# A change to a kernel

A Trainium2 kernel in raw Bass. Each change is traced through the code before it is run; then its result is given, and at the end why.

## The inputs

From the reference program:

~~~python
kernel_name = 'mk_gnn_preln_d1_gnn_r8_7db78e'
~~~

The reference program's inputs, by name, type and shape:

~~~text
x: float32 [6250, 64]
src: int32 [200000]
dst: int32 [200000]
edge_attr_64: float32 [200000, 64]
L0_gnn_Wq: float32 [3, 64, 64]
L0_gnn_bq: float32 [3, 64]
L0_gnn_Wk: float32 [3, 64, 64]
L0_gnn_bk: float32 [3, 64]
L0_gnn_Wv: float32 [3, 64, 64]
L0_gnn_bv: float32 [3, 64]
L0_gnn_We: float32 [3, 64, 64]
L0_gnn_Ws: float32 [3, 64, 64]
L0_gnn_bs: float32 [3, 64]
L0_gnn_ln_gamma: float32 [2, 64]
L0_gnn_ln_beta: float32 [2, 64]
~~~

## The kernel

This version passes the check below. Parts that the changes do not touch are left out, as marked.

~~~python
from contextlib import ExitStack
import numpy as np
import concourse.bass as bass
from concourse import mybir
F32 = mybir.dt.float32
I32 = mybir.dt.int32
ALU = mybir.AluOpType
ACT = mybir.ActivationFunctionType
AX = mybir.AxisListType.X
N, E, D, LAYERS = 6250, 200000, 64, 3
P = 128
EPS = 1e-5
BLOCKS = -(-N // P)
NPAD = BLOCKS * P
TILES = 4
C = TILES * P
LOG_C = C.bit_length() - 1
SLOTS = 4
STEPS = -(-(E // C + BLOCKS) // SLOTS) * SLOTS
ROUNDS = STEPS // SLOTS
SAMPLE = 32
EPAD = P * BLOCKS * SAMPLE
FAR = 1 << 20
ZW = 2 * D + 1
HW = D + 2
NG = 7
GROUPS = BLOCKS // NG
LOW = -1e30
NORM_OPS, MEAN_OPS = 7, 1
LOWER = -1e35
assert EPAD >= E + C and GROUPS * NG == BLOCKS
def program(nc, x, ends, dst_rows, edge_attr, wq_t, w_keys, w_values, w_skip, gamma, beta, out):
    h_table = nc.dram_tensor("h_table", (NPAD, D), F32).ap()
    with ExitStack() as ctx:
        def sb(name, shape, dt=F32):
            return ctx.enter_context(nc.sbuf_tensor(name, shape, dt))
        def sem(name):
            return ctx.enter_context(nc.semaphore(name))
        iota_i = sb("iota_i", [P, STEPS], I32)
        iota_row = sb("iota_row", [P, STEPS])
        iota_pi = sb("iota_pi", [P, 1], I32)
        iota_p = sb("iota_p", [P, 1])
        ident = sb("ident", [P, P])
# ... lines 44 to 58 left out
        less_prev = sb("less_prev", [P, P])
        earlier = sb("earlier", [P, P])
        n_edges = sb("n_edges", [P, 1])
        n_i = sb("n_i", [P, 1], I32)
# ... lines 63 to 67 left out
        begun = sb("begun", [P, STEPS])
        is_later = sb("is_later", [P, P])
        at_f = sb("at_f", [1, STEPS])
        at_c = sb("at_c", [1, STEPS])
# ... lines 72 to 74 left out
        same = sb("same", [P, STEPS])
        cap = sb("cap", [P, STEPS])
        pair = sb("pair", [P, SLOTS, TILES * 2], I32)
        z = sb("z", [P, SLOTS, TILES, ZW])
        qq = sb("qq", [P, SLOTS, ZW])
        rel = sb("rel", [P, SLOTS, TILES])
        alpha = sb("alpha", [P, SLOTS, TILES])
        less_max = sb("less_max", [P, SLOTS, TILES])
        prob = sb("prob", [P, SLOTS, TILES])
        at_node = sb("at_node", [P, 2, C])
        barred = sb("barred", [P, 2, C])
        weigh = sb("weigh", [P, 2, TILES, P])
        scratch_z = sb("scratch_z", [P, TILES, ZW])
        scratch_c = sb("scratch_c", [P, C])
        max_before = sb("max_before", [P, SLOTS])
        max_step = sb("max_step", [P, SLOTS])
        max_now = sb("max_now", [P, SLOTS])
        max_fell = sb("max_fell", [P, SLOTS])
        rescale = sb("rescale", [P, SLOTS])
        total = sb("total", [P, SLOTS, ZW])
# ... lines 95 to 102 left out
        u_all = sb("u_all", [P, BLOCKS, ZW])
# ... lines 104 to 116 left out
        bank = [ctx.enter_context(nc.psum_tensor(f"bank{i}", [P, 512], F32)) for i in range(8)]
        dst_row, alpha_row = bank[0], bank[1]
        q_edge = [bank[2], bank[3]]
        sums = [bank[4], bank[5]]
        edge_max = bank[6]
        s_x, s_dst, s_w, s_norm, weights_in, s_iota = map(sem, (
            "s_x", "s_dst", "s_w", "s_norm", "weights_in", "s_iota"))
        prep_dve, prep_dve2, coarse_ready, pe_prep, row_ready, s_window = map(sem, (
            "prep_dve", "prep_dve2", "coarse_ready", "pe_prep", "row_ready", "s_window"))
        start_ready, n_steps_ready, base_ready, begun_ready, base_step_ready, s_table = map(sem, (
            "start_ready", "n_steps_ready", "base_ready", "begun_ready", "base_step_ready", "s_table"))
        rel_ready, dst_row_ready, at_node_ready, barred_ready, q_edge_ready, alpha_ready = map(sem, (
            "rel_ready", "dst_row_ready", "at_node_ready", "barred_ready", "q_edge_ready", "alpha_ready"))
        alpha_row_ready, max_before_ready, max_step_ready, max_now_ready, max_fell_ready, rescale_ready = map(sem, (
            "alpha_row_ready", "max_before_ready", "max_step_ready", "max_now_ready", "max_fell_ready", "rescale_ready"))
        edge_max_ready, less_max_ready, prob_ready, weigh_ready, sums_ready, total_ready = map(sem, (
            "edge_max_ready", "less_max_ready", "prob_ready", "weigh_ready", "sums_ready", "total_ready"))
        total_kept, norm_dve, variance_ready, deviation_ready, h_ready, h_stored = map(sem, (
            "total_kept", "norm_dve", "variance_ready", "deviation_ready", "h_ready", "h_stored"))
        wqk_done, wqk_ready, qt_done, qt_ready, qq_done, qq_ready = map(sem, (
            "wqk_done", "wqk_ready", "qt_done", "qt_ready", "qq_done", "qq_ready"))
        mean_dve, mean_ready, weights_ready, hx_g_ready, hx_h_ready, zt_done, zt_ready, ht_done, ht_ready = map(sem, (
            "mean_dve", "mean_ready", "weights_ready", "hx_g_ready", "hx_h_ready", "zt_done", "zt_ready", "ht_done", "ht_ready"))
        new_done, new_ready, last_dve, shifted_ready, exp_ready, sum_ready = map(sem, (
            "new_done", "new_ready", "last_dve", "shifted_ready", "exp_ready", "sum_ready"))
        log_ready, out_ready, s_out = map(sem, (
            "log_ready", "out_ready", "s_out"))
        pair_loaded = [sem(f"pair_loaded{u}") for u in range(SLOTS)]
        edge_loaded = [sem(f"edge_loaded{u}") for u in range(SLOTS)]
        h_loaded = [sem(f"h_loaded{u}") for u in range(SLOTS)]
        passed_sp, passed_pool, passed_dve, passed_pe = map(sem, ("passed_sp", "passed_pool", "passed_dve", "passed_pe"))
        block = ctx.enter_context(nc.Block())
        def node_view(t):
            return t.rearrange("(b p) d -> p b d", p=P)
        @block.sync
        def _(sp):
            sp.dma_start(dst_all[:, :], dst_rows.rearrange("(p k) c -> p (k c)", p=P)).then_inc(s_dst, 16)
            sp.dma_start(x_in[:, :, :], node_view(x)).then_inc(s_x, 16)
            def load_weights(l):
                sp.dma_start(wq_sb[:, :], wq_t[bass.ds(l, 1), :, :].rearrange("o a b -> (o a) b")).then_inc(weights_in, 16)
                sp.dma_start(wk_sb[:, :], w_keys[bass.ds(l, 1), :, :].rearrange("o a b -> (o a) b")).then_inc(weights_in, 16)
            def load_out_weights(l):
                sp.dma_start(wv_sb[:, :], w_values[bass.ds(l, 1), :, :].rearrange("o a b -> (o a) b")).then_inc(s_w, 16)
                sp.dma_start(ws_sb[:, :], w_skip[bass.ds(l, 1), :, :].rearrange("o a b -> (o a) b")).then_inc(s_w, 16)
            def load_norm(l):
                sp.dma_start(gamma_sb[:, :], gamma[bass.ds(l, 1), :].partition_broadcast(P)).then_inc(s_norm, 16)
                sp.dma_start(beta_sb[:, :], beta[bass.ds(l, 1), :].partition_broadcast(P)).then_inc(s_norm, 16)
            def store_h(l):
                sp.wait_ge(h_ready, l + 1)
                sp.dma_start(node_view(h_table), hx[:, :, 0:D]).then_inc(h_stored, 16)
                sp.wait_ge(qq_ready, (l + 1) * GROUPS)
                sp.sem_inc(passed_sp, 1)
                sp.wait_ge(h_stored, (l + 1) * 16)
                sp.sem_inc(passed_sp, 1)
            def load_step(s, u):
                at = sp.value_load(step_edge[0:1, bass.ds(s, 1)], min_val=0, max_val=E)
                b = sp.value_load(step_block[0:1, bass.ds(s, 1)], min_val=0, max_val=BLOCKS - 1)
                sp.dma_start(pair[:, u, :], ends[bass.ds(at, C), :].rearrange("(p k) o -> p (k o)", p=P))\
                    .then_inc(pair_loaded[u], 16)
                sp.dma_start(z[:, u, :, D:2 * D], edge_attr[bass.ds(at, C), :].rearrange("(p k) d -> p k d", p=P))\
                    .then_inc(edge_loaded[u], 16)
                sp.dma_start(qq[:, u, :], qq_all[:, bass.ds(b, 1), :].rearrange("p o d -> p (o d)"))\
                    .then_inc(edge_loaded[u], 16)
            def keep_total(l, s, u):
                b = sp.value_load(step_block[0:1, bass.ds(s, 1)], min_val=0, max_val=BLOCKS - 1)
                sp.wait_ge(total_ready, l * STEPS + s + 2)
                sp.dma_start(u_all[:, bass.ds(b, 1), :].rearrange("p o d -> p (o d)"), total[:, u, :])\
                    .then_inc(total_kept, 16)
            def edge_phase(l):
                for u in range(SLOTS):
                    load_step(u, u)
                with sp.Fori(0, ROUNDS - 1) as r:
                    for u in range(SLOTS):
                        s = r * SLOTS + u
                        keep_total(l, s, u)
                        load_step(s + SLOTS, u)
                        sp.wait_ge(total_kept, (l * STEPS + s + 1) * 16)
                        sp.sem_inc(passed_sp, 1)
                for u in range(SLOTS):
                    s = STEPS - SLOTS + u
                    keep_total(l, s, u)
                    sp.wait_ge(total_kept, (l * STEPS + s + 1) * 16)
                    sp.sem_inc(passed_sp, 1)
            load_weights(0)
            sp.wait_ge(s_table, 1)
# ... lines 202 to 218 left out
        def _(pool):
# ... lines 220 to 222 left out
            pool.indirect_dma_start(window[0:BLOCKS + 1, :], None, dst_rows[:, :],
                                    bass.IndirectOffsetOnAxis(ap=row_i[0:BLOCKS + 1, 0:1], axis=0)).then_inc(s_window, 16)
            with pool.Fori(0, LAYERS * ROUNDS) as g:
                for u in range(SLOTS):
                    pool.wait_ge(pair_loaded[u], (g + 1) * 16)
                    pool.sem_inc(passed_pool, 1)
                    for j in range(TILES):
                        pool.indirect_dma_start(z[:, u, j, 0:D], None, h_table[:, :],
                                                bass.IndirectOffsetOnAxis(ap=pair[:, u, 2 * j:2 * j + 1], axis=0))\
                            .then_inc(h_loaded[u], 16)
        def spread_over(t, n):
            return t.rearrange("p (b o) -> p b o", o=1).broadcast_to([t.shape[0], t.shape[1], n])
        def per_block(t):
            return t.rearrange("p (o d) -> p o d", o=1).broadcast_to([P, BLOCKS, t.shape[1]])
        @block.vector
        def _(dve):
            V = nc.vector
            def chain(name, base=0):
                n = [0]
                def step(instruction):
                    n[0] += 1
                    instruction.then_inc(name, 1)
                    dve.wait_ge(name, base + n[0])
                return step
            B1 = BLOCKS + 1
            did = chain(prep_dve)
            V.memset(z[:, :, :, 2 * D:ZW], 1.0)
            V.memset(hx[:, :, D:HW], 1.0)
            V.memset(total[:, :, :], 0.0).then_inc(total_ready, 1)
            V.memset(max_now[:, :], LOW).then_inc(max_now_ready, 1)
            V.memset(ones[:, :], 1.0)
# ... lines 254 to 287 left out
            V.scalar_tensor_tensor(base[0:BLOCKS, :], first_step[0:BLOCKS, :], -float(C), start_col[0:BLOCKS, :],
                                   ALU.mult, ALU.add).then_inc(base_ready, 1)
            V.tensor_scalar(begun[0:BLOCKS, :], iota_row[0:BLOCKS, :], first_step[0:BLOCKS, 0:1], None,
                            ALU.is_ge).then_inc(begun_ready, 1)
            dve.wait_ge(pe_prep, 4)
            V.tensor_copy(base_step[0:BLOCKS, :], bank[3][0:BLOCKS, 0:1]).then_inc(base_step_ready, 1)
            V.tensor_scalar(at_c[:, :], iota_row[0:1, :], float(C), None, ALU.mult).then_inc(prep_dve2, 1)
            dve.wait_ge(pe_prep, 5)
            dve.wait_ge(prep_dve2, 1)
            did(V.tensor_tensor(at_f[:, :], bank[4][0:1, 0:STEPS], at_c[:, :], ALU.add))
            did(V.tensor_scalar(at_c[:, :], at_f[:, :], float(E), None, ALU.min))
            V.tensor_copy(step_edge[:, :], at_c[:, :])
            dve.wait_ge(pe_prep, 6)
# ... lines 301 to 304 left out
            V.memset(cap[:, 0:1], LOWER)
            did(V.tensor_scalar(cap[:, 1:STEPS], same[:, 1:STEPS], -2 * LOWER, LOWER, ALU.mult, ALU.add))
            def norm(n, norms_done, src, finish):
                did = chain(norm_dve, norms_done)
                did(V.tensor_reduce(stat[:, :], src, AX, ALU.add))
                did(V.tensor_scalar(spread[:, :], stat[:, :], 1.0 / D, None, ALU.mult))
                did(V.tensor_tensor(work[:, :, :], src, spread_over(spread[:, :], D), ALU.subtract))
                did(V.tensor_tensor(new[:, :, :], work[:, :, :], work[:, :, :], ALU.mult))
                did(V.tensor_reduce(stat[:, :], new[:, :, :], AX, ALU.add))
                V.tensor_scalar(spread[:, :], stat[:, :], 1.0 / D, EPS, ALU.mult, ALU.add).then_inc(variance_ready, 1)
                dve.wait_ge(deviation_ready, n + 1)
                did(V.reciprocal(inverse[:, :], deviation[:, :]))
                did(V.tensor_tensor(work[:, :, :], work[:, :, :], spread_over(inverse[:, :], D), ALU.mult))
                finish(did)
            def finish_first(did):
                V.tensor_scalar(hx[:, :, 0:D], work[:, :, :], 0.0, None, ALU.max).then_inc(h_ready, 1)
# ... lines 321 to 334 left out
            def rel_of(l, r, s, u):
                dve.wait_ge(pair_loaded[u], (l * ROUNDS + r + 1) * 16)
                dst = pair[:, u, :].rearrange("p (j c) -> p j c", c=2)[:, :, 1]
                V.tensor_scalar(rel[:, u, :], dst, node_0[:, bass.ds(s, 1)], None, ALU.subtract).then_inc(rel_ready, 1)
            def at_node_of(l, s, u):
                dve.wait_ge(dst_row_ready, l * STEPS + s + 1)
                V.tensor_scalar(at_node[:, u % 2, :], dst_row[:, 0:C], iota_p[:, 0:1], None, ALU.is_equal)\
                    .then_inc(at_node_ready, 1)
            def alpha_of(l, r, s, u):
                dve.wait_ge(q_edge_ready, l * STEPS + s + 1)
                dve.wait_ge(edge_loaded[u], (l * ROUNDS + r + 1) * 32)
                dve.wait_ge(h_loaded[u], (l * ROUNDS + r + 1) * 16 * TILES)
                for j in range(TILES):
                    last = V.tensor_tensor_reduce(scratch_z[:, j, :], q_edge[j // 2][:, (j % 2) * 256:(j % 2) * 256 + ZW], z[:, u, j, :],
                                                  1.0, 0.0, ALU.mult, ALU.add, alpha[:, u, j:j + 1])
                last.then_inc(alpha_ready, 1)
            def step(l, r, s, u, ahead):
                g = l * STEPS + s
                before, v = (u - 1) % SLOTS, (u + 1) % SLOTS
                nr = r + (u + 1) // SLOTS
                if ahead:
                    rel_of(l, nr, s + 1, v)
                dve.wait_ge(max_now_ready, g + 1)
                V.tensor_scalar(max_before[:, u:u + 1], max_now[:, before:before + 1], cap[:, bass.ds(s, 1)], None, ALU.min)\
                    .then_inc(max_before_ready, 1)
                dve.wait_ge(alpha_row_ready, g + 1)
                dve.wait_ge(barred_ready, g + 1)
                dve.sem_inc(passed_dve, 1)
                V.tensor_tensor_reduce(scratch_c[:, :], alpha_row[:, 0:C], barred[:, u % 2, :], 1.0, LOW, ALU.add, ALU.max,
                                       max_step[:, u:u + 1]).then_inc(max_step_ready, 1)
                dve.wait_ge(max_before_ready, g + 1)
                dve.wait_ge(max_step_ready, g + 1)
                V.tensor_tensor(max_now[:, u:u + 1], max_before[:, u:u + 1], max_step[:, u:u + 1], ALU.max)\
                    .then_inc(max_now_ready, 1)
                if ahead:
                    at_node_of(l, s + 1, v)
                dve.wait_ge(max_now_ready, g + 2)
                V.tensor_tensor(max_fell[:, u:u + 1], max_before[:, u:u + 1], max_now[:, u:u + 1], ALU.subtract)\
                    .then_inc(max_fell_ready, 1)
                dve.wait_ge(edge_max_ready, g + 1)
                V.tensor_tensor(less_max[:, u, :], alpha[:, u, :], edge_max[:, 0:TILES], ALU.subtract)\
                    .then_inc(less_max_ready, 1)
                dve.wait_ge(prob_ready, g + 1)
                for j in range(TILES):
                    V.tensor_scalar(weigh[:, u % 2, j, :], iota_row[:, 0:P], rel[:, u, j:j + 1], prob[:, u, j:j + 1],
                                    ALU.is_equal, ALU.mult).then_inc(weigh_ready, 1)
                if ahead:
                    alpha_of(l, nr, s + 1, v)
                else:
                    dve.wait_ge(total_kept, (g - SLOTS + 1) * 16)
                dve.wait_ge(sums_ready, g + 1)
                dve.wait_ge(rescale_ready, g + 1)
                dve.wait_ge(total_ready, g + 1)
                V.scalar_tensor_tensor(total[:, u, :], total[:, before, :], rescale[:, u:u + 1], sums[u % 2][:, 0:ZW],
                                       ALU.mult, ALU.add).then_inc(total_ready, 1)
            def edge_phase(l):
                rel_of(l, 0, 0, 0)
                at_node_of(l, 0, 0)
                alpha_of(l, 0, 0, 0)
                with dve.Fori(0, ROUNDS - 1) as r:
                    for u in range(SLOTS):
                        step(l, r, r * SLOTS + u, u, True)
                for u in range(SLOTS):
                    step(l, ROUNDS - 1, STEPS - SLOTS + u, u, u < SLOTS - 1)
            def outputs(l):
                did = chain(mean_dve, l * MEAN_OPS)
                dve.wait_ge(total_kept, (l + 1) * STEPS * 16)
# ... lines 402 to 436 left out
        def _(act):
            A = nc.scalar
            def barred_of(g, u):
                act.wait_ge(at_node_ready, g + 1)
                A.activation(barred[:, u % 2, :], at_node[:, u % 2, :], ACT.Copy, bias=LOW, scale=-LOW)\
                    .then_inc(barred_ready, 1)
            def step(g, u, ahead):
                if ahead:
                    barred_of(g + 1, u + 1)
                act.wait_ge(max_fell_ready, g + 1)
                A.activation(rescale[:, u:u + 1], max_fell[:, u:u + 1], ACT.Exp).then_inc(rescale_ready, 1)
                act.wait_ge(less_max_ready, g + 1)
                A.activation(prob[:, u, :], less_max[:, u, :], ACT.Exp).then_inc(prob_ready, 1)
            def edge_phase(l):
                barred_of(l * STEPS, 0)
                with act.Fori(0, ROUNDS - 1) as r:
                    for u in range(SLOTS):
                        step(l * STEPS + r * SLOTS + u, u, True)
                for u in range(SLOTS):
                    step(l * STEPS + STEPS - SLOTS + u, u, u < SLOTS - 1)
            def make_qq(n):
                act.wait_ge(h_ready, n + 1)
                act.wait_ge(wqk_done, n + 1)
                A.activation(wqk[:, :], bank[7][0:D + 1, 0:ZW], ACT.Copy, scale=float(D) ** -0.5).then_inc(wqk_ready, 1)
                with act.Fori(0, GROUPS) as g:
                    A.activation(hx_g[:, :, 0:D + 1], hx[:, bass.ds(g * NG, NG), 0:D + 1], ACT.Copy).then_inc(hx_g_ready, 1)
                    act.wait_ge(qt_done, n * GROUPS + g + 1)
                    A.activation(ht[0:D + 1, 0:4, :], bank[0][0:D + 1, :].rearrange("p (i n) -> p i n", n=P), ACT.Copy)
                    A.activation(ht[0:D + 1, 4:NG, :], bank[1][0:D + 1, 0:(NG - 4) * P].rearrange("p (i n) -> p i n", n=P),
                                 ACT.Copy).then_inc(qt_ready, 1)
            def outputs(l):
                act.wait_ge(weights_ready, l + 1)
                with act.Fori(0, GROUPS) as g:
                    A.activation(hx_g[:, :, :], hx[:, bass.ds(g * NG, NG), :], ACT.Copy).then_inc(hx_h_ready, 1)
                    act.wait_ge(zt_done, l * GROUPS + g + 1)
                    A.activation(zt[:, 0:4, :], bank[0][:, :].rearrange("p (i n) -> p i n", n=P), ACT.Copy)
                    A.activation(zt[:, 4:NG, :], bank[1][:, 0:(NG - 4) * P].rearrange("p (i n) -> p i n", n=P),
                                 ACT.Copy).then_inc(zt_ready, 1)
                    act.wait_ge(new_done, l * GROUPS + g + 1)
                    A.activation(new[:, bass.ds(g * NG, NG), :], bank[4][:, 0:NG * D].rearrange("p (i d) -> p i d", d=D),
                                 ACT.Relu).then_inc(new_ready, 1)
            def norm(n):
                act.wait_ge(variance_ready, n + 1)
                A.activation(deviation[:, :], spread[:, :], ACT.Sqrt).then_inc(deviation_ready, 1)
# ... lines 481 to 494 left out
        def _(pe):
            T = nc.tensor
            B1 = BLOCKS + 1
            def product(out, left, right, start=True, stop=True):
                return T.matmul(out, left, right, start=start, stop=stop)
# ... lines 500 to 505 left out
            pe.wait_ge(base_ready, 1)
            product(bank[3][0:BLOCKS, 0:1], less_prev[0:BLOCKS, 0:BLOCKS], base[0:BLOCKS, :]).then_inc(pe_prep, 1)
            pe.wait_ge(base_step_ready, 1)
            pe.wait_ge(begun_ready, 1)
            product(bank[4][0:1, 0:STEPS], base_step[0:BLOCKS, :], begun[0:BLOCKS, :]).then_inc(pe_prep, 1)
            product(bank[5][:, 0:STEPS], is_later[0:BLOCKS, :], begun[0:BLOCKS, :]).then_inc(pe_prep, 1)
            def dst_row_of(g, u):
                pe.wait_ge(rel_ready, g + 1)
                for j in range(TILES):
                    last = T.transpose(dst_row[:, j * P:(j + 1) * P], rel[:, u, j:j + 1].broadcast_to([P, P]), ident[:, :])
                last.then_inc(dst_row_ready, 1)
            def q_edge_of(l, r, g, u):
                pe.wait_ge(at_node_ready, g + 1)
                pe.wait_ge(edge_loaded[u], (l * ROUNDS + r + 1) * 32)
                for j in range(TILES):
                    last = product(q_edge[j // 2][:, (j % 2) * 256:(j % 2) * 256 + ZW],
                                   at_node[:, u % 2, j * P:(j + 1) * P], qq[:, u, :])
                last.then_inc(q_edge_ready, 1)
            def step(l, r, s, u, ahead):
                g = l * STEPS + s
                v, nr = (u + 1) % SLOTS, r + (u + 1) // SLOTS
                pe.wait_ge(alpha_ready, g + 1)
                for j in range(TILES):
                    last = T.transpose(alpha_row[:, j * P:(j + 1) * P], alpha[:, u, j:j + 1].broadcast_to([P, P]), ident[:, :])
                last.then_inc(alpha_row_ready, 1)
                if ahead:
                    dst_row_of(g + 1, v)
                pe.wait_ge(max_now_ready, g + 2)
                for j in range(TILES):
                    last = product(edge_max[:, j:j + 1], at_node[:, u % 2, j * P:(j + 1) * P], max_now[:, u:u + 1])
                last.then_inc(edge_max_ready, 1)
                if ahead:
                    q_edge_of(l, nr, g + 1, v)
                for j in range(TILES):
                    pe.wait_ge(weigh_ready, g * TILES + j + 1)
                    last = product(sums[u % 2][:, 0:ZW], weigh[:, u % 2, j, :], z[:, u, j, :], j == 0, j == TILES - 1)
                last.then_inc(sums_ready, 1)
            def edge_phase(l):
                dst_row_of(l * STEPS, 0)
                q_edge_of(l, 0, l * STEPS, 0)
                with pe.Fori(0, ROUNDS - 1) as r:
                    for u in range(SLOTS):
                        step(l, r, r * SLOTS + u, u, True)
                for u in range(SLOTS):
                    step(l, ROUNDS - 1, STEPS - SLOTS + u, u, u < SLOTS - 1)
            def make_qq(n):
                pe.wait_ge(weights_in, (n + 1) * 32)
                product(bank[7][0:D + 1, 0:ZW], wq_sb[:, :], wk_sb[:, :]).then_inc(wqk_done, 1)
                pe.wait_ge(wqk_ready, n + 1)
                pe.sem_inc(passed_pe, 1)
                with pe.Fori(0, GROUPS) as g:
                    pe.wait_ge(hx_g_ready, n * GROUPS + g + 1)
                    for i in range(NG):
                        last = T.transpose(bank[i // 4][0:D + 1, (i % 4) * P:(i % 4 + 1) * P],
                                           hx_g[:, i, 0:D + 1], ident[:, :])
                    last.then_inc(qt_done, 1)
                    pe.wait_ge(qt_ready, n * GROUPS + g + 1)
                    for i in range(NG):
                        last = product(bank[2 + i // 3][:, (i % 3) * ZW:(i % 3 + 1) * ZW], ht[0:D + 1, i, :], wqk[:, :])
                    last.then_inc(qq_done, 1)
                    pe.wait_ge(qq_ready, n * GROUPS + g + 1)
# ... lines 567 to 594 left out
def kernel(x, src, dst, edge_attr_64, L0_gnn_Wq, L0_gnn_bq, L0_gnn_Wk, L0_gnn_bk, L0_gnn_Wv, L0_gnn_bv, L0_gnn_We,
# ... lines 596 to 599 left out
    src, dst, edge_attr = np.asarray(src), np.asarray(dst), np.asarray(edge_attr_64)
    wq, wk, wv, we, ws = map(np.asarray, (L0_gnn_Wq, L0_gnn_Wk, L0_gnn_Wv, L0_gnn_We, L0_gnn_Ws))
    bq, bk, bv, bs = (np.asarray(b)[:, None, :] for b in (L0_gnn_bq, L0_gnn_bk, L0_gnn_bv, L0_gnn_bs))
    def turned(a):
        return a.transpose(0, 2, 1)
# ... lines 605 to 619 left out
    args = [nc.dram_tensor(name, a.shape, mybir.dt.from_np(a.dtype), kind="ExternalInput").ap() for name, a in laid.items()]
    out = nc.dram_tensor("out_0", (N, D), F32, kind="ExternalOutput").ap()
# ... lines 622 to 624 left out
~~~

## The check

Each version is built for the chip and then run in the instruction-level simulator with its race detector on. The run must end, and the outputs must be finite and agree with the reference within bounds. A version can fail by a data race, a semaphore race, a deadlock, NaN or inf, wrong values, a read of memory that it has not written, or a refusal by the build. The simulator fills memory that was never written with NaN and refuses most reads of bytes that still belong to an earlier tile. The race detector takes semaphore waits and drains, with what follows from them, as order. Queue order serves between TensorE's matmuls and transposes, except in the row-tile case below; on another engine it does not order a compute instruction's write after an earlier compute instruction's read, whatever the distance. It also counts as data races, when nothing orders them, two engines on one PSUM bank and 32-partition quadrant, reads included; two matmuls from different row tiles of one tiling mode into one bank and quadrant; and two Pool instructions in which different Q7 cores both read or both write the same 16 partitions, the cores being counted from each operand's start partition. A wait on an engine's compute instruction covers its earlier compute instructions. Most reads of SBUF or PSUM bytes last written under another tensor's name are refused, padding included.

## Change 1, to the kernel above

~~~diff
--- before.py
+++ after.py
@@ -59,6 +59,8 @@
         less_prev = sb("less_prev", [P, P])
         earlier = sb("earlier", [P, P])
         n_edges = sb("n_edges", [P, 1])
+        end_col = sb("end_col", [P, 1])
+        end_step = sb("end_step", [P, 1])
         n_i = sb("n_i", [P, 1], I32)
         n_shifted = sb("n_shifted", [P, 1], I32)
         n_steps = sb("n_steps", [P, 1])
@@ -66,6 +68,11 @@
         base = sb("base", [P, 1])
         base_step = sb("base_step", [P, 1])
         begun = sb("begun", [P, STEPS])
+        left_f = sb("left_f", [1, STEPS])
+        left_i = sb("left_i", [1, STEPS], I32)
+        left_t = sb("left_t", [1, STEPS], I32)
+        left_n = sb("left_n", [1, STEPS])
+        step_tiles = sb("step_tiles", [1, STEPS], I32)
         is_later = sb("is_later", [P, P])
         at_f = sb("at_f", [1, STEPS])
         at_c = sb("at_c", [1, STEPS])
@@ -76,20 +83,19 @@
         cap = sb("cap", [P, STEPS])
         pair = sb("pair", [P, SLOTS, TILES * 2], I32)
         z = sb("z", [P, SLOTS, TILES, ZW])
+        instead = sb("instead", [1, SLOTS * TILES], I32)
         qq = sb("qq", [P, SLOTS, ZW])
         rel = sb("rel", [P, SLOTS, TILES])
         alpha = sb("alpha", [P, SLOTS, TILES])
-        less_max = sb("less_max", [P, SLOTS, TILES])
-        prob = sb("prob", [P, SLOTS, TILES])
         at_node = sb("at_node", [P, 2, C])
         barred = sb("barred", [P, 2, C])
+        masked = sb("masked", [P, 2, C])
+        prob_row = sb("prob_row", [P, 2, C])
         weigh = sb("weigh", [P, 2, TILES, P])
         scratch_z = sb("scratch_z", [P, TILES, ZW])
-        scratch_c = sb("scratch_c", [P, C])
-        max_before = sb("max_before", [P, SLOTS])
+        less_before = sb("less_before", [P, SLOTS])
         max_step = sb("max_step", [P, SLOTS])
-        max_now = sb("max_now", [P, SLOTS])
-        max_fell = sb("max_fell", [P, SLOTS])
+        less_now = sb("less_now", [P, SLOTS])
         rescale = sb("rescale", [P, SLOTS])
         total = sb("total", [P, SLOTS, ZW])
         x_in = sb("x_in", [P, BLOCKS, D])
@@ -117,30 +123,36 @@
         bank = [ctx.enter_context(nc.psum_tensor(f"bank{i}", [P, 512], F32)) for i in range(8)]
         dst_row, alpha_row = bank[0], bank[1]
         q_edge = [bank[2], bank[3]]
-        sums = [bank[4], bank[5]]
-        edge_max = bank[6]
-        s_x, s_dst, s_w, s_norm, weights_in, s_iota = map(sem, (
-            "s_x", "s_dst", "s_w", "s_norm", "weights_in", "s_iota"))
-        prep_dve, prep_dve2, coarse_ready, pe_prep, row_ready, s_window = map(sem, (
-            "prep_dve", "prep_dve2", "coarse_ready", "pe_prep", "row_ready", "s_window"))
-        start_ready, n_steps_ready, base_ready, begun_ready, base_step_ready, s_table = map(sem, (
-            "start_ready", "n_steps_ready", "base_ready", "begun_ready", "base_step_ready", "s_table"))
-        rel_ready, dst_row_ready, at_node_ready, barred_ready, q_edge_ready, alpha_ready = map(sem, (
-            "rel_ready", "dst_row_ready", "at_node_ready", "barred_ready", "q_edge_ready", "alpha_ready"))
-        alpha_row_ready, max_before_ready, max_step_ready, max_now_ready, max_fell_ready, rescale_ready = map(sem, (
-            "alpha_row_ready", "max_before_ready", "max_step_ready", "max_now_ready", "max_fell_ready", "rescale_ready"))
-        edge_max_ready, less_max_ready, prob_ready, weigh_ready, sums_ready, total_ready = map(sem, (
-            "edge_max_ready", "less_max_ready", "prob_ready", "weigh_ready", "sums_ready", "total_ready"))
-        total_kept, norm_dve, variance_ready, deviation_ready, h_ready, h_stored = map(sem, (
-            "total_kept", "norm_dve", "variance_ready", "deviation_ready", "h_ready", "h_stored"))
-        wqk_done, wqk_ready, qt_done, qt_ready, qq_done, qq_ready = map(sem, (
-            "wqk_done", "wqk_ready", "qt_done", "qt_ready", "qq_done", "qq_ready"))
-        mean_dve, mean_ready, weights_ready, hx_g_ready, hx_h_ready, zt_done, zt_ready, ht_done, ht_ready = map(sem, (
-            "mean_dve", "mean_ready", "weights_ready", "hx_g_ready", "hx_h_ready", "zt_done", "zt_ready", "ht_done", "ht_ready"))
-        new_done, new_ready, last_dve, shifted_ready, exp_ready, sum_ready = map(sem, (
-            "new_done", "new_ready", "last_dve", "shifted_ready", "exp_ready", "sum_ready"))
-        log_ready, out_ready, s_out = map(sem, (
-            "log_ready", "out_ready", "s_out"))
+        sums = bank[4]
+        weigh_t = bank[5]
+        s_x, s_dst, s_w, s_norm, weights_in = map(sem, (
+            "s_x", "s_dst", "s_w", "s_norm", "weights_in"))
+        s_iota, prep_dve, prep_dve2, coarse_ready, pe_prep = map(sem, (
+            "s_iota", "prep_dve", "prep_dve2", "coarse_ready", "pe_prep"))
+        row_ready, s_window, start_ready, n_steps_ready, base_ready = map(sem, (
+            "row_ready", "s_window", "start_ready", "n_steps_ready", "base_ready"))
+        begun_ready, base_step_ready, s_table, rel_ready, dst_row_ready = map(sem, (
+            "begun_ready", "base_step_ready", "s_table", "rel_ready", "dst_row_ready"))
+        at_node_ready, barred_ready, q_edge_ready, alpha_ready, alpha_row_ready = map(sem, (
+            "at_node_ready", "barred_ready", "q_edge_ready", "alpha_ready", "alpha_row_ready"))
+        max_step_ready, less_before_ready, less_now_ready, prob_row_ready, weigh_t_ready = map(sem, (
+            "max_step_ready", "less_before_ready", "less_now_ready", "prob_row_ready", "weigh_t_ready"))
+        tiles_ready, end_ready, end_step_ready, rescale_ready, weigh_ready = map(sem, (
+            "tiles_ready", "end_ready", "end_step_ready", "rescale_ready", "weigh_ready"))
+        sums_ready, total_ready, total_kept, norm_dve, variance_ready = map(sem, (
+            "sums_ready", "total_ready", "total_kept", "norm_dve", "variance_ready"))
+        deviation_ready, h_ready, h_stored, wqk_done, wqk_ready = map(sem, (
+            "deviation_ready", "h_ready", "h_stored", "wqk_done", "wqk_ready"))
+        qt_done, qt_ready, qq_done, qq_ready, mean_dve = map(sem, (
+            "qt_done", "qt_ready", "qq_done", "qq_ready", "mean_dve"))
+        mean_ready, weights_ready, hx_g_ready, hx_h_ready, zt_done = map(sem, (
+            "mean_ready", "weights_ready", "hx_g_ready", "hx_h_ready", "zt_done"))
+        zt_ready, ht_done, ht_ready, new_done, new_ready = map(sem, (
+            "zt_ready", "ht_done", "ht_ready", "new_done", "new_ready"))
+        last_dve, shifted_ready, exp_ready, sum_ready, log_ready = map(sem, (
+            "last_dve", "shifted_ready", "exp_ready", "sum_ready", "log_ready"))
+        out_ready, s_out = map(sem, (
+            "out_ready", "s_out"))
         pair_loaded = [sem(f"pair_loaded{u}") for u in range(SLOTS)]
         edge_loaded = [sem(f"edge_loaded{u}") for u in range(SLOTS)]
         h_loaded = [sem(f"h_loaded{u}") for u in range(SLOTS)]
@@ -171,15 +183,16 @@
             def load_step(s, u):
                 at = sp.value_load(step_edge[0:1, bass.ds(s, 1)], min_val=0, max_val=E)
                 b = sp.value_load(step_block[0:1, bass.ds(s, 1)], min_val=0, max_val=BLOCKS - 1)
-                sp.dma_start(pair[:, u, :], ends[bass.ds(at, C), :].rearrange("(p k) o -> p (k o)", p=P))\
+                sp.dma_start(pair[:, u, :].rearrange("p (k o) -> p k o", o=2), ends[bass.ds(at, C), :].rearrange("(k p) o -> p k o", p=P))\
                     .then_inc(pair_loaded[u], 16)
-                sp.dma_start(z[:, u, :, D:2 * D], edge_attr[bass.ds(at, C), :].rearrange("(p k) d -> p k d", p=P))\
+                sp.dma_start(z[:, u, :, D:2 * D], edge_attr[bass.ds(at, C), :].rearrange("(k p) d -> p k d", p=P))\
                     .then_inc(edge_loaded[u], 16)
                 sp.dma_start(qq[:, u, :], qq_all[:, bass.ds(b, 1), :].rearrange("p o d -> p (o d)"))\
                     .then_inc(edge_loaded[u], 16)
             def keep_total(l, s, u):
                 b = sp.value_load(step_block[0:1, bass.ds(s, 1)], min_val=0, max_val=BLOCKS - 1)
                 sp.wait_ge(total_ready, l * STEPS + s + 2)
+                sp.wait_ge(total_kept, (l * STEPS + s + SLOTS) * 16)
                 sp.dma_start(u_all[:, bass.ds(b, 1), :].rearrange("p o d -> p (o d)"), total[:, u, :])\
                     .then_inc(total_kept, 16)
             def edge_phase(l):
@@ -190,14 +203,13 @@
                         s = r * SLOTS + u
                         keep_total(l, s, u)
                         load_step(s + SLOTS, u)
-                        sp.wait_ge(total_kept, (l * STEPS + s + 1) * 16)
-                        sp.sem_inc(passed_sp, 1)
                 for u in range(SLOTS):
                     s = STEPS - SLOTS + u
                     keep_total(l, s, u)
-                    sp.wait_ge(total_kept, (l * STEPS + s + 1) * 16)
-                    sp.sem_inc(passed_sp, 1)
             load_weights(0)
+            sp.wait_ge(total_ready, 1)
+            for u in range(SLOTS):
+                sp.dma_start(u_all[:, u, :], total[:, u, :]).then_inc(total_kept, 16)
             sp.wait_ge(s_table, 1)
             store_h(0)
             with sp.Fori(0, LAYERS - 1) as l:
@@ -222,14 +234,20 @@
             pool.wait_ge(row_ready, 1)
             pool.indirect_dma_start(window[0:BLOCKS + 1, :], None, dst_rows[:, :],
                                     bass.IndirectOffsetOnAxis(ap=row_i[0:BLOCKS + 1, 0:1], axis=0)).then_inc(s_window, 16)
-            with pool.Fori(0, LAYERS * ROUNDS) as g:
+            pool.wait_ge(tiles_ready, 1)
+            with pool.Fori(0, LAYERS) as l, pool.Fori(0, ROUNDS) as r:
                 for u in range(SLOTS):
-                    pool.wait_ge(pair_loaded[u], (g + 1) * 16)
+                    pool.wait_ge(pair_loaded[u], (l * ROUNDS + r + 1) * 16)
                     pool.sem_inc(passed_pool, 1)
+                    tiles = pool.value_load(step_tiles[0:1, bass.ds(r * SLOTS + u, 1)], min_val=0, max_val=TILES)
                     for j in range(TILES):
-                        pool.indirect_dma_start(z[:, u, j, 0:D], None, h_table[:, :],
-                                                bass.IndirectOffsetOnAxis(ap=pair[:, u, 2 * j:2 * j + 1], axis=0))\
-                            .then_inc(h_loaded[u], 16)
+                        with pool.If(tiles > j):
+                            pool.indirect_dma_start(z[:, u, j, 0:D], None, h_table[:, :],
+                                                    bass.IndirectOffsetOnAxis(ap=pair[:, u, 2 * j:2 * j + 1], axis=0))\
+                                .then_inc(h_loaded[u], 16)
+                        with pool.Else():
+                            pool.dma_start(instead[0:1, u * TILES + j:u * TILES + j + 1], pair[0:1, u, 0:1])\
+                                .then_inc(h_loaded[u], 16)
         def spread_over(t, n):
             return t.rearrange("p (b o) -> p b o", o=1).broadcast_to([t.shape[0], t.shape[1], n])
         def per_block(t):
@@ -246,10 +264,10 @@
                 return step
             B1 = BLOCKS + 1
             did = chain(prep_dve)
-            V.memset(z[:, :, :, 2 * D:ZW], 1.0)
+            V.memset(z[:, :, :, :], 1.0)
             V.memset(hx[:, :, D:HW], 1.0)
             V.memset(total[:, :, :], 0.0).then_inc(total_ready, 1)
-            V.memset(max_now[:, :], LOW).then_inc(max_now_ready, 1)
+            V.memset(less_now[:, :], -LOW).then_inc(less_now_ready, 1)
             V.memset(ones[:, :], 1.0)
             dve.wait_ge(s_iota, 2)
             V.tensor_copy(iota_row[:, :], iota_i[:, :])
@@ -287,23 +305,33 @@
             did(V.tensor_copy(first_step[0:BLOCKS, :], bank[2][0:BLOCKS, 0:1]))
             V.scalar_tensor_tensor(base[0:BLOCKS, :], first_step[0:BLOCKS, :], -float(C), start_col[0:BLOCKS, :],
                                    ALU.mult, ALU.add).then_inc(base_ready, 1)
+            V.tensor_tensor(end_col[0:BLOCKS, :], n_edges[0:BLOCKS, :], start_col[0:BLOCKS, :], ALU.add).then_inc(end_ready, 1)
             V.tensor_scalar(begun[0:BLOCKS, :], iota_row[0:BLOCKS, :], first_step[0:BLOCKS, 0:1], None,
                             ALU.is_ge).then_inc(begun_ready, 1)
             dve.wait_ge(pe_prep, 4)
             V.tensor_copy(base_step[0:BLOCKS, :], bank[3][0:BLOCKS, 0:1]).then_inc(base_step_ready, 1)
             V.tensor_scalar(at_c[:, :], iota_row[0:1, :], float(C), None, ALU.mult).then_inc(prep_dve2, 1)
             dve.wait_ge(pe_prep, 5)
+            V.tensor_copy(end_step[0:BLOCKS, :], bank[6][0:BLOCKS, 0:1]).then_inc(end_step_ready, 1)
+            dve.wait_ge(pe_prep, 6)
             dve.wait_ge(prep_dve2, 1)
             did(V.tensor_tensor(at_f[:, :], bank[4][0:1, 0:STEPS], at_c[:, :], ALU.add))
             did(V.tensor_scalar(at_c[:, :], at_f[:, :], float(E), None, ALU.min))
             V.tensor_copy(step_edge[:, :], at_c[:, :])
-            dve.wait_ge(pe_prep, 6)
+            dve.wait_ge(pe_prep, 7)
             did(V.tensor_copy(node_0[:, :], bank[5][:, 0:STEPS]))
             did(V.tensor_scalar(at_f[:, :], node_0[0:1, :], 1.0 / P, None, ALU.mult))
             V.tensor_copy(step_block[:, :], at_f[:, :]).then_inc(s_table, 1)
             did(V.tensor_tensor(same[:, 1:STEPS], node_0[:, 1:STEPS], node_0[:, 0:STEPS - 1], ALU.is_equal))
-            V.memset(cap[:, 0:1], LOWER)
-            did(V.tensor_scalar(cap[:, 1:STEPS], same[:, 1:STEPS], -2 * LOWER, LOWER, ALU.mult, ALU.add))
+            V.memset(cap[:, 0:1], -LOWER)
+            did(V.tensor_scalar(cap[:, 1:STEPS], same[:, 1:STEPS], 2 * LOWER, -LOWER, ALU.mult, ALU.add))
+            dve.wait_ge(pe_prep, 8)
+            did(V.tensor_tensor(left_f[:, :], bank[6][0:1, 0:STEPS], at_c[:, :], ALU.subtract))
+            did(V.tensor_scalar(left_n[:, :], left_f[:, :], float(P - C), None, ALU.add))
+            did(V.tensor_copy(left_i[:, :], left_n[:, :]))
+            did(V.tensor_scalar(left_t[:, :], left_i[:, :], P.bit_length() - 1, None, ALU.arith_shift_right))
+            did(V.tensor_scalar(left_f[:, :], left_t[:, :], 0.0, float(TILES), ALU.max, ALU.min))
+            V.tensor_copy(step_tiles[:, :], left_f[:, :]).then_inc(tiles_ready, 1)
             def norm(n, norms_done, src, finish):
                 did = chain(norm_dve, norms_done)
                 did(V.tensor_reduce(stat[:, :], src, AX, ALU.add))
@@ -341,64 +369,62 @@
                 V.tensor_scalar(at_node[:, u % 2, :], dst_row[:, 0:C], iota_p[:, 0:1], None, ALU.is_equal)\
                     .then_inc(at_node_ready, 1)
             def alpha_of(l, r, s, u):
-                dve.wait_ge(q_edge_ready, l * STEPS + s + 1)
                 dve.wait_ge(edge_loaded[u], (l * ROUNDS + r + 1) * 32)
                 dve.wait_ge(h_loaded[u], (l * ROUNDS + r + 1) * 16 * TILES)
                 for j in range(TILES):
+                    if j % 2 == 0:
+                        dve.wait_ge(q_edge_ready, (l * STEPS + s) * TILES + j + 2)
                     last = V.tensor_tensor_reduce(scratch_z[:, j, :], q_edge[j // 2][:, (j % 2) * 256:(j % 2) * 256 + ZW], z[:, u, j, :],
                                                   1.0, 0.0, ALU.mult, ALU.add, alpha[:, u, j:j + 1])
                 last.then_inc(alpha_ready, 1)
-            def step(l, r, s, u, ahead):
+            def maximum_of(l, s, u):
+                g, before = l * STEPS + s, (u - 1) % SLOTS
+                dve.wait_ge(less_now_ready, g + 1)
+                V.tensor_scalar(less_before[:, u:u + 1], less_now[:, before:before + 1], cap[:, bass.ds(s, 1)], None, ALU.max)\
+                    .then_inc(less_before_ready, 1)
+                dve.wait_ge(barred_ready, g + 1)
+                dve.wait_ge(alpha_row_ready, g + 1)
+                dve.sem_inc(passed_dve, 1)
+                V.tensor_tensor_reduce(masked[:, u % 2, :], alpha_row[:, 0:C], barred[:, u % 2, :], 1.0, LOW, ALU.add, ALU.max,
+                                       max_step[:, u:u + 1]).then_inc(max_step_ready, 1)
+                dve.wait_ge(less_before_ready, g + 1)
+                dve.wait_ge(max_step_ready, g + 1)
+                V.scalar_tensor_tensor(less_now[:, u:u + 1], max_step[:, u:u + 1], -1.0, less_before[:, u:u + 1],
+                                       ALU.mult, ALU.min).then_inc(less_now_ready, 1)
+            def total_of(l, s, u):
                 g = l * STEPS + s
-                before, v = (u - 1) % SLOTS, (u + 1) % SLOTS
-                nr = r + (u + 1) // SLOTS
-                if ahead:
-                    rel_of(l, nr, s + 1, v)
-                dve.wait_ge(max_now_ready, g + 1)
-                V.tensor_scalar(max_before[:, u:u + 1], max_now[:, before:before + 1], cap[:, bass.ds(s, 1)], None, ALU.min)\
-                    .then_inc(max_before_ready, 1)
-                dve.wait_ge(alpha_row_ready, g + 1)
-                dve.wait_ge(barred_ready, g + 1)
-                dve.sem_inc(passed_dve, 1)
-                V.tensor_tensor_reduce(scratch_c[:, :], alpha_row[:, 0:C], barred[:, u % 2, :], 1.0, LOW, ALU.add, ALU.max,
-                                       max_step[:, u:u + 1]).then_inc(max_step_ready, 1)
-                dve.wait_ge(max_before_ready, g + 1)
-                dve.wait_ge(max_step_ready, g + 1)
-                V.tensor_tensor(max_now[:, u:u + 1], max_before[:, u:u + 1], max_step[:, u:u + 1], ALU.max)\
-                    .then_inc(max_now_ready, 1)
+                dve.wait_ge(total_kept, (g + 1) * 16)
+                dve.wait_ge(rescale_ready, g + 1)
+                dve.wait_ge(total_ready, g + 1)
+                dve.wait_ge(sums_ready, g + 1)
+                V.scalar_tensor_tensor(total[:, u, :], total[:, (u - 1) % SLOTS, :], rescale[:, u:u + 1], sums[:, 0:ZW],
+                                       ALU.mult, ALU.add).then_inc(total_ready, 1)
+            def step(l, r, s, u, rel2=True, ahead=True, total1=True):
+                v, w = (u + 1) % SLOTS, (u + 2) % SLOTS
+                if rel2:
+                    rel_of(l, r + (u + 2) // SLOTS, s + 2, w)
+                maximum_of(l, s, u)
                 if ahead:
                     at_node_of(l, s + 1, v)
-                dve.wait_ge(max_now_ready, g + 2)
-                V.tensor_tensor(max_fell[:, u:u + 1], max_before[:, u:u + 1], max_now[:, u:u + 1], ALU.subtract)\
-                    .then_inc(max_fell_ready, 1)
-                dve.wait_ge(edge_max_ready, g + 1)
-                V.tensor_tensor(less_max[:, u, :], alpha[:, u, :], edge_max[:, 0:TILES], ALU.subtract)\
-                    .then_inc(less_max_ready, 1)
-                dve.wait_ge(prob_ready, g + 1)
-                for j in range(TILES):
-                    V.tensor_scalar(weigh[:, u % 2, j, :], iota_row[:, 0:P], rel[:, u, j:j + 1], prob[:, u, j:j + 1],
-                                    ALU.is_equal, ALU.mult).then_inc(weigh_ready, 1)
+                if total1:
+                    total_of(l, s - 1, (u - 1) % SLOTS)
                 if ahead:
-                    alpha_of(l, nr, s + 1, v)
-                else:
-                    dve.wait_ge(total_kept, (g - SLOTS + 1) * 16)
-                dve.wait_ge(sums_ready, g + 1)
-                dve.wait_ge(rescale_ready, g + 1)
-                dve.wait_ge(total_ready, g + 1)
-                V.scalar_tensor_tensor(total[:, u, :], total[:, before, :], rescale[:, u:u + 1], sums[u % 2][:, 0:ZW],
-                                       ALU.mult, ALU.add).then_inc(total_ready, 1)
+                    alpha_of(l, r + (u + 1) // SLOTS, s + 1, v)
             def edge_phase(l):
                 rel_of(l, 0, 0, 0)
+                rel_of(l, 0, 1, 1)
                 at_node_of(l, 0, 0)
                 alpha_of(l, 0, 0, 0)
+                step(l, 0, 0, 0, total1=False)
                 with dve.Fori(0, ROUNDS - 1) as r:
-                    for u in range(SLOTS):
-                        step(l, r, r * SLOTS + u, u, True)
-                for u in range(SLOTS):
-                    step(l, ROUNDS - 1, STEPS - SLOTS + u, u, u < SLOTS - 1)
+                    for i in range(1, SLOTS + 1):
+                        step(l, r + i // SLOTS, r * SLOTS + i, i % SLOTS)
+                for u in range(1, SLOTS):
+                    step(l, ROUNDS - 1, STEPS - SLOTS + u, u, rel2=u < SLOTS - 2, ahead=u < SLOTS - 1)
+                total_of(l, STEPS - 1, SLOTS - 1)
             def outputs(l):
                 did = chain(mean_dve, l * MEAN_OPS)
-                dve.wait_ge(total_kept, (l + 1) * STEPS * 16)
+                dve.wait_ge(total_kept, ((l + 1) * STEPS + SLOTS) * 16)
                 weight = u_all[:, :, 2 * D:ZW].rearrange("p b o -> p (b o)")
                 V.tensor_scalar(hx[:, :, D + 1:HW].rearrange("p b o -> p (b o)"), weight, 0.0, None, ALU.is_gt)
                 did(V.tensor_scalar(stat[:, :], weight, 1e-30, None, ALU.max))
@@ -440,19 +466,24 @@
                 act.wait_ge(at_node_ready, g + 1)
                 A.activation(barred[:, u % 2, :], at_node[:, u % 2, :], ACT.Copy, bias=LOW, scale=-LOW)\
                     .then_inc(barred_ready, 1)
-            def step(g, u, ahead):
+            def step(g, u, ahead=True):
+                act.wait_ge(less_now_ready, g + 2)
+                A.activation(prob_row[:, u % 2, :], masked[:, u % 2, :], ACT.Exp, bias=less_now[:, u:u + 1])\
+                    .then_inc(prob_row_ready, 1)
+                A.activation(rescale[:, u:u + 1], less_before[:, u:u + 1], ACT.Exp, bias=less_now[:, u:u + 1], scale=-1.0)\
+                    .then_inc(rescale_ready, 1)
                 if ahead:
-                    barred_of(g + 1, u + 1)
-                act.wait_ge(max_fell_ready, g + 1)
-                A.activation(rescale[:, u:u + 1], max_fell[:, u:u + 1], ACT.Exp).then_inc(rescale_ready, 1)
-                act.wait_ge(less_max_ready, g + 1)
-                A.activation(prob[:, u, :], less_max[:, u, :], ACT.Exp).then_inc(prob_ready, 1)
+                    barred_of(g + 1, (u + 1) % SLOTS)
+                act.wait_ge(weigh_t_ready, g + 1)
+                A.activation(weigh[:, u % 2, :, :], weigh_t[:, 0:C].rearrange("p (j n) -> p j n", n=P), ACT.Copy)\
+                    .then_inc(weigh_ready, 1)
             def edge_phase(l):
                 barred_of(l * STEPS, 0)
+                step(l * STEPS, 0)
                 with act.Fori(0, ROUNDS - 1) as r:
-                    for u in range(SLOTS):
-                        step(l * STEPS + r * SLOTS + u, u, True)
-                for u in range(SLOTS):
+                    for i in range(1, SLOTS + 1):
+                        step(l * STEPS + r * SLOTS + i, i % SLOTS)
+                for u in range(1, SLOTS):
                     step(l * STEPS + STEPS - SLOTS + u, u, u < SLOTS - 1)
             def make_qq(n):
                 act.wait_ge(h_ready, n + 1)
@@ -505,10 +536,14 @@
             product(bank[2][0:BLOCKS, 0:1], earlier[0:BLOCKS, 0:BLOCKS], n_steps[0:BLOCKS, :]).then_inc(pe_prep, 1)
             pe.wait_ge(base_ready, 1)
             product(bank[3][0:BLOCKS, 0:1], less_prev[0:BLOCKS, 0:BLOCKS], base[0:BLOCKS, :]).then_inc(pe_prep, 1)
+            pe.wait_ge(end_ready, 1)
+            product(bank[6][0:BLOCKS, 0:1], less_prev[0:BLOCKS, 0:BLOCKS], end_col[0:BLOCKS, :]).then_inc(pe_prep, 1)
             pe.wait_ge(base_step_ready, 1)
             pe.wait_ge(begun_ready, 1)
             product(bank[4][0:1, 0:STEPS], base_step[0:BLOCKS, :], begun[0:BLOCKS, :]).then_inc(pe_prep, 1)
             product(bank[5][:, 0:STEPS], is_later[0:BLOCKS, :], begun[0:BLOCKS, :]).then_inc(pe_prep, 1)
+            pe.wait_ge(end_step_ready, 1)
+            product(bank[6][0:1, 0:STEPS], end_step[0:BLOCKS, :], begun[0:BLOCKS, :]).then_inc(pe_prep, 1)
             def dst_row_of(g, u):
                 pe.wait_ge(rel_ready, g + 1)
                 for j in range(TILES):
@@ -518,36 +553,42 @@
                 pe.wait_ge(at_node_ready, g + 1)
                 pe.wait_ge(edge_loaded[u], (l * ROUNDS + r + 1) * 32)
                 for j in range(TILES):
-                    last = product(q_edge[j // 2][:, (j % 2) * 256:(j % 2) * 256 + ZW],
-                                   at_node[:, u % 2, j * P:(j + 1) * P], qq[:, u, :])
-                last.then_inc(q_edge_ready, 1)
-            def step(l, r, s, u, ahead):
-                g = l * STEPS + s
-                v, nr = (u + 1) % SLOTS, r + (u + 1) // SLOTS
+                    product(q_edge[j // 2][:, (j % 2) * 256:(j % 2) * 256 + ZW],
+                            at_node[:, u % 2, j * P:(j + 1) * P], qq[:, u, :]).then_inc(q_edge_ready, 1)
+            def alpha_row_of(g, u):
                 pe.wait_ge(alpha_ready, g + 1)
                 for j in range(TILES):
                     last = T.transpose(alpha_row[:, j * P:(j + 1) * P], alpha[:, u, j:j + 1].broadcast_to([P, P]), ident[:, :])
                 last.then_inc(alpha_row_ready, 1)
+            def sums_of(g, u):
+                pe.wait_ge(weigh_ready, g + 1)
+                for j in range(TILES):
+                    last = product(sums[:, 0:ZW], weigh[:, u % 2, j, :], z[:, u, j, :], j == 0, j == TILES - 1)
+                last.then_inc(sums_ready, 1)
+            def step(l, r, s, u, dst_row2=True, ahead=True, sums1=True):
+                g = l * STEPS + s
+                alpha_row_of(g, u)
+                if sums1:
+                    sums_of(g - 1, (u - 1) % SLOTS)
                 if ahead:
-                    dst_row_of(g + 1, v)
-                pe.wait_ge(max_now_ready, g + 2)
+                    q_edge_of(l, r + (u + 1) // SLOTS, g + 1, (u + 1) % SLOTS)
+                pe.wait_ge(prob_row_ready, g + 1)
                 for j in range(TILES):
-                    last = product(edge_max[:, j:j + 1], at_node[:, u % 2, j * P:(j + 1) * P], max_now[:, u:u + 1])
-                last.then_inc(edge_max_ready, 1)
-                if ahead:
-                    q_edge_of(l, nr, g + 1, v)
-                for j in range(TILES):
-                    pe.wait_ge(weigh_ready, g * TILES + j + 1)
-                    last = product(sums[u % 2][:, 0:ZW], weigh[:, u % 2, j, :], z[:, u, j, :], j == 0, j == TILES - 1)
-                last.then_inc(sums_ready, 1)
+                    last = T.transpose(weigh_t[:, j * P:(j + 1) * P], prob_row[:, u % 2, j * P:(j + 1) * P], ident[:, :])
+                last.then_inc(weigh_t_ready, 1)
+                if dst_row2:
+                    dst_row_of(g + 2, (u + 2) % SLOTS)
             def edge_phase(l):
                 dst_row_of(l * STEPS, 0)
                 q_edge_of(l, 0, l * STEPS, 0)
+                dst_row_of(l * STEPS + 1, 1)
+                step(l, 0, 0, 0, sums1=False)
                 with pe.Fori(0, ROUNDS - 1) as r:
-                    for u in range(SLOTS):
-                        step(l, r, r * SLOTS + u, u, True)
-                for u in range(SLOTS):
-                    step(l, ROUNDS - 1, STEPS - SLOTS + u, u, u < SLOTS - 1)
+                    for i in range(1, SLOTS + 1):
+                        step(l, r + i // SLOTS, r * SLOTS + i, i % SLOTS)
+                for u in range(1, SLOTS):
+                    step(l, ROUNDS - 1, STEPS - SLOTS + u, u, dst_row2=u < SLOTS - 2, ahead=u < SLOTS - 1)
+                sums_of(l * STEPS + STEPS - 1, SLOTS - 1)
             def make_qq(n):
                 pe.wait_ge(weights_in, (n + 1) * 32)
                 product(bank[7][0:D + 1, 0:ZW], wq_sb[:, :], wk_sb[:, :]).then_inc(wqk_done, 1)
~~~

### Trace

1. The diff in order.
- New SBUF: `end_col`, `end_step`, `left_*`, `step_tiles`, `instead`, `masked`, `prob_row`, `less_before`, `less_now`. `scratch_c`, `max_before`, `max_now`, `max_fell`, `less_max` and `prob` go.
- PSUM: `sums` is now bank 4 alone, `weigh_t` is bank 5, and bank 6 serves only the prep. The semaphore list is redrawn.
- SP: edges are laid out as `(k p)`. `keep_total` gains a wait on `total_kept`, the waits after it go, and four starting DMAs increment `total_kept`.
- Pool: the gather sits under `If(tiles > j)`, with a small DMA in `Else`.
- DVE: the memset of `z` is whole, the tile counts are computed, the maximum is negated, and `total_of` runs one step late.
- ACT: exp of a whole row, and a copy of `weigh_t` out of PSUM.
- PE: transposes of `prob_row`, sums one step late, `q_edge_ready` four times a step.

2. Prep counts. PE now increments `pe_prep` as 4 (bank 3), 5 (bank 6, `end_col`), 6 (bank 4), 7 (bank 5), 8 (bank 6, row). DVE waits 5 before `end_step`, 6 before reading bank 4, 7 before `node_0`, 8 before `left_f`. PE rewrites bank 6 only after `end_step_ready`. No cycle: `end_ready` and `begun_ready` are issued before DVE waits for 4. These agree.

3. Tile count. The added constant is P-C = -384. Is that right for a ceiling? If `n_edges` were the plain count, 512 edges left would give 1 tile. The lines that define `n_edges` are left out. If it carries the C-1 that rounds the shift to `n_steps`, the value is left+127, and the shift by 7 gives the ceiling. Nothing printed contradicts that, so no fault can be placed here.

4. Pool. For each slot either branch gives 16 to `h_loaded[u]`, so four tiles give 64 a round, and `alpha_of` waits 16*TILES per round. A skipped tile leaves `z[:, u, j, 0:D]` from an earlier round, or 1.0 from `V.memset(z[:, :, :, :], 1.0)`, so nothing unwritten is read. `instead` is rewritten a round later, after `h_loaded`, `total_ready` and `pair_loaded`. Closed.

5. PSUM reuse in a middle step g.
- Bank 0: `dst_row_of(g+2)` follows `q_edge_of(g+1)`, which waits `at_node_ready` g+2, so DVE's read is done.
- Bank 1: the next `alpha_row_of` waits `alpha_ready` g+2, which DVE issues after `maximum_of(g)`.
- Banks 2 and 3: DVE reads bank 2 after 4g+2 and bank 3 after 4g+4; PE refills after `alpha_ready`.
- Bank 4: `sums_of(g)` stands behind `alpha_ready` g+2, and DVE issues `total_of(g-1)` before that `alpha_of`.
- Bank 5: transposes of g come after `sums_of(g-1)`, which waits `weigh_ready` g, so ACT's copy is over.
All closed.

6. SBUF double buffers. `masked[u%2]`: DVE waits `barred_ready` g+1, and ACT issues that barred after exp of g-1. `prob_row`: ACT has passed `weigh_t_ready` g-1 before writing g. `weigh`: `weigh_t_ready` g+1 covers `sums_of(g-2)`. `barred` of g+1 follows `less_now_ready` g+2. `rescale`: the same wait is behind `total_of(g-2)`. Closed.

7. Values. At a new block `cap` is 1e35, so `less_before` is at least 1e35 and `rescale` is exp of a hugely negative number, 0. Within a block `cap` is -1e35 and is inert. A node without an edge so far gets exp(-1e30+1e30) = 1 for every edge; its first real maximum rescales that to 0. A node with no edge at all would keep a finite but wrong weight. With 200000 edges on 6250 nodes the mean degree is 32, so this chiefly concerns the 22 padding rows, which are outside `out`.

8. Progress. DVE's `rel_of(s+2)` needs the load behind `keep_total(s-2)`, which needs `total_of(s-2)`, issued in DVE step s-1. `total_of(g)` needs the DMA of g-4. The last trip ends with `total_of(l, STEPS-1, 3)` and `sums_of` of the same step. No cycle.

9. `total_kept` in the steady state. `keep_total` of step g waits `(g + SLOTS) * 16` before issuing, so all four starting DMAs and those of 0..g-1 have landed: one DMA in flight. `total_of(g)` waits `(g + 1) * 16`. For g=10 that is 176, i.e. four starting DMAs plus steps 0..6, and step 7's DMA is issued only at 176. The wait has one meaning, and `total[:, 2, :]`, read by step 6's DMA, is free.

10. `total_kept` at the start. SP issues `sp.dma_start(u_all[:, u, :], total[:, u, :]).then_inc(total_kept, 16)` for u = 0..3 with nothing between. DVE's first `total_of(0, 0, 0)` waits `(0+1)*16` = 16 and overwrites `total[:, 0, :]`; the next trips wait 32 and 48. Which DMA does 16 stand for? The Trainium skill's DMA page says that two DMAs in flight on one semaphore can fill each other's count, engine by engine, and that completion is not FIFO per issuing engine. So 16 may come from u=1, or from parts of all four, while u=0 still reads `total[:, 0, :]`.

11. Does another wait order all four earlier? SP's next lines wait `s_table`, then `store_h(0)` waits `h_ready`, `qq_ready` and `h_stored`; none is `total_kept`. The printed wait for 64 is in `keep_total(0)`, after `wait_ge(total_ready, 2)`, which is itself given by `total_of(0)`. `edge_loaded` and `pair_loaded` come from other DMAs, and sharing a queue orders nothing. Lines left out around SP's layer loop come after `store_h(0)` and show nothing here. In time the four finish long before step 0, but no wait says so. The waits 16, 32 and 48 can each be met by different increments.

12. Companion checks. The shared DMA semaphores `edge_loaded` (32) and `h_loaded` (64) are waited at full sums only. `outputs` waits `((l+1)*STEPS+SLOTS)*16`, a full sum. `u_all` blocks 0..3 are rewritten after 64 is seen. Only the three early waits are partial.

13. Forecast. The pipeline's data hand-offs close. What stays open is the partial wait on `total_kept` over four concurrent DMAs, present on every schedule as an ambiguity of the wait, with a possible overwrite of `total` as its consequence. The semaphore race is expected to be reported first. The remaining doubt is whether the detector is strict about increments that have in fact all arrived.

Verdict before the run: it fails with a semaphore race (chance of passing: 33 in 100).

### Result

The version failed with a data race.

~~~text
PsumBankConflict: PSUM bank conflict (core 0): PE WRITE(bank4) and the earlier DVE READ(bank4) both use PSUM bank 4, partitions 0-31, and nothing orders them: the earlier instruction is DVE instruction #6680 and engine PE is only synchronized with DVE instructions through #6679.
Prior Instruction I-1938 : DVE TensorScalarPtr wait:S[sums_ready]>=R[DVE_tmp_1858] out=[dt.float32@total_set+258:[[516, 128], [1, 129]]] in=[dt.float32@total_set+129:[[516, 128], [1, 129]], dt.float32@rescale_set+2:[[4, 128], [1, 1]], dt.float32@bank4_set:[[512, 128], [1, 129]]] op0=AluOpType.mult reverse0=False op1=AluOpType.add reverse1=False apply_transpose=False is_tensor_scalar_addr=False is_scalar_tensor_tensor=True is_tensor_tensor_scan=False negate_second_output=False  update:S[total_ready]++1
Current Instruction I-3085 :  PE Matmult wait:S[weigh_ready]>=R[PE_tmp_3041] out=[dt.float32@bank4_set:[[512, 128], [1, 129]]] in=[dt.float32@z_set+1548:[[2064, 128], [1, 129]], dt.float32@weigh_set+512:[[1024, 128], [1, 128]]] start_tensor_calc=True stop_tensor_calc=False tile_size=(128, 128) tile_position=(0, 0) 
~~~

## Trying a fix

The message has DVE's `total_of` into slot 2 (`total_set+258`, `rescale_set+2`) reading bank 4, and PE's `sums_of` for slot 3 (`z_set+1548` is 3 * 516) writing it; PE knows DVE only through #6679, not #6680. In the trips, `sums_of(g)` is covered by `alpha_ready` g+2, issued after `total_of(g-1)`. At the layer's end DVE's step STEPS-1 has `ahead` false: `total_of(STEPS-2)` follows `maximum_of`, no `alpha_of` follows it, and `weigh_ready` derives from `less_now_ready` before it. The single `sums = bank[4]` set this off at the closing `sums_of`. A repair must order that call after `total_of(STEPS-2)`, keeping one bank. That read gives `total_ready` the value l*STEPS+STEPS. Other printed bank reuses keep their covering waits.

~~~diff
--- before.py
+++ after.py
@@ -589,4 +589,5 @@
                 for u in range(1, SLOTS):
                     step(l, ROUNDS - 1, STEPS - SLOTS + u, u, dst_row2=u < SLOTS - 2, ahead=u < SLOTS - 1)
+                pe.wait_ge(total_ready, l * STEPS + STEPS)
                 sums_of(l * STEPS + STEPS - 1, SLOTS - 1)
             def make_qq(n):
~~~

The starting memset gives `total_ready` 1 and `total_of(g)` gives g+2, so the new wait covers exactly the read of STEPS-2. The next increment needs the closing `sums_ready`, so it comes after the wait, and `total_of(STEPS-2)` needs nothing from that product: no cycle. The remaining risk is a second fault that the first hid, in the outputs or later layers, or a report on the four starting `total_kept` DMAs, though the run passed their first waits. Chance of passing: 84 in 100.

The patched version passed the check.

The check now passes, so the added wait orders the tail product after the read of bank 4. It shows nothing about a chip, on which the patched version was not run. The patch cures the fault and keeps the whole change. It gives up only that product's freedom to start before the read ends, once a layer. The same wait at g + 1 inside `sums_of` would also serve, but would wait in each step.

## Why change 1 failed

The rule is that one engine may write a PSUM bank and 32-partition quadrant anew only after another engine's last read there, and that order has to follow from waits and drains; queue order on PE says nothing of DVE.

Before the change more than one thing protected these lines. `sums[u % 2]` alternated banks, and `max_now_ready` g+2, on which PE waited before its products, was issued by DVE after the previous step's total, in the last step too.

On a chip nothing else holds PE back. If DVE is late, the matmul overwrites the sums or collides; the Trainium skill's PSUM page gives a TensorE write against a VectorE read in one bank and quadrant as an error with wrong data.

The trace in hindsight. Step 5 holds for the middle step it names, but it stopped there: "`sums_of(g)` stands behind `alpha_ready` g+2, and DVE issues `total_of(g-1)` before that `alpha_of`." The last step has no such `alpha_of`; step 8 visited the tail for progress alone. Step 13 carried the error on: "The pipeline's data hand-offs close" is false at the tail.

Steps 10, 11 and 13 and the verdict expected a race from the early `total_kept` waits. Neither run reported one, and the patched version keeps those four DMAs and the waits of 16, 32 and 48. A count of 16 alone does not identify one DMA, but step 11's "sharing a queue orders nothing" is too broad: within one ring a later packet's write comes after an earlier packet's read.

The loads of step 0 are issued from SP after the four DMAs. By the Trainium skill's DMA page, transfers of 128 partitions from one issuer spread over the same 16 engines, one ring on each. DVE waits for the full `edge_loaded[0]`, the `qq` load included, before its first `total_of`. By then the four DMAs have read `total`, so step 10's overwrite is excluded by a wait, against step 11's "no wait says so".

To carry over. When a double-buffered PSUM bank becomes single in a skewed pipeline, trace the write-after-read order again in each peeled step, with every call that `ahead` switches off removed.
